# Stage-boundary waits of the macaron kernel recounted from a base of one, with several tensor-engine waits merged

A Trainium2 kernel in raw Bass, reviewed for correctness before it was run.

## The reference

~~~python
import numpy as np
import jax
import jax.numpy as jnp
def _softmax(x, axis=-1):
    return jax.nn.softmax(x, axis=axis)
def _gelu(x):
    return jax.nn.gelu(x, approximate=True)
def _silu(x):
    return jax.nn.silu(x)
def _sigmoid(x):
    return jax.nn.sigmoid(x)
def _layernorm(x, axis=-1, eps=1e-05):
    m = jnp.mean(x, axis=axis, keepdims=True)
    v = jnp.var(x, axis=axis, keepdims=True)
    return (x - m) / jnp.sqrt(v + eps)
def _scatter_add(tgt, idx, src, axis=0):
    return tgt.at[idx].add(src)
def _segment_sum(src, seg, n):
    return jax.ops.segment_sum(src, seg, n)
kernel_name = 'mk_macaron_d1_jaxref_r8_d8ef2b'
def setup_inputs(seed: int=0):
    np.random.seed(seed)
    _w = jnp.asarray
    def _L0_attn_setup():
        import jax, jax.numpy as jnp
        import numpy as np
        D_MODEL = 128
        N_HEADS = 16
        D_HEAD = D_MODEL // N_HEADS
        BATCH = 2
        SEQ = 256
        key = jax.random.key(seed)
        ks = jax.random.split(key, 5)
        s = 1.0 / np.sqrt(D_MODEL)
        return {'x': jax.random.normal(ks[0], (BATCH, SEQ, D_MODEL), dtype=jnp.float32), 'W_qkv': jax.random.normal(ks[1], (3 * D_MODEL, D_MODEL), dtype=jnp.float32) * s, 'b_qkv': jax.random.normal(ks[2], (3 * D_MODEL,), dtype=jnp.float32) * 0.01, 'W_out': jax.random.normal(ks[3], (D_MODEL, D_MODEL), dtype=jnp.float32) * s, 'b_out': jax.random.normal(ks[4], (D_MODEL,), dtype=jnp.float32) * 0.01}
    _L0_attn_in = _L0_attn_setup()
    def _L0_ffn_setup():
        import jax, jax.numpy as jnp
        import numpy as np
        B, S, D = (2, 256, 128)
        H, E, P, K = (8, 8, 128, 2)
        SCALE = 1.0 / np.sqrt(P)
        def _get_sel_gate(x, w, route_scale):
            logits = jnp.einsum('bsd,ed->bse', x, w).astype(jnp.float32)
            raw = logits.reshape(x.shape[0], x.shape[1], H, E)
            probs = jax.nn.sigmoid(raw)
            vals, idx = jax.lax.top_k(probs, K)
            vals = vals / jnp.clip(vals.sum(-1, keepdims=True), 1e-09)
            vals = vals * route_scale
            gate = (jax.nn.one_hot(idx, E, dtype=vals.dtype) * vals[..., None]).sum(-2)
            return gate
        key = jax.random.key(seed)
        ks = jax.random.split(key, 8)
        std = 1.0 / np.sqrt(D)
        return {'x': jax.random.normal(ks[0], (B, S, D), jnp.float32), 'q_w': jax.random.normal(ks[1], (H * P, D), jnp.float32) * std, 'k_w': jax.random.normal(ks[2], (H * P, D), jnp.float32) * std, 'v_w': jax.random.normal(ks[3], (H * E, D, P), jnp.float32) * std, 'o_w': jax.random.normal(ks[4], (H * E, P, D), jnp.float32) * (1.0 / np.sqrt(H * P)), 'sel_v_w': jax.random.normal(ks[5], (H * E, D), jnp.float32) * std, 'sel_o_w': jax.random.normal(ks[6], (H * E, D), jnp.float32) * std, 'route_scale': jnp.ones((1,), jnp.float32)}
    _L0_ffn_in = _L0_ffn_setup()
    _d = {'L0_attn_x': _L0_attn_in['x'], 'L0_attn_W_qkv': _L0_attn_in['W_qkv'], 'L0_attn_b_qkv': _L0_attn_in['b_qkv'], 'L0_attn_W_out': _L0_attn_in['W_out'], 'L0_attn_b_out': _L0_attn_in['b_out'], 'L0_ffn_q_w': _L0_ffn_in['q_w'], 'L0_ffn_k_w': _L0_ffn_in['k_w'], 'L0_ffn_v_w': _L0_ffn_in['v_w'], 'L0_ffn_o_w': _L0_ffn_in['o_w'], 'L0_ffn_sel_v_w': _L0_ffn_in['sel_v_w'], 'L0_ffn_sel_o_w': _L0_ffn_in['sel_o_w'], 'L0_ffn_route_scale': _L0_ffn_in['route_scale']}
    _x0 = _d['L0_attn_x']
    _d['L0_attn_x'] = jax.random.normal(jax.random.fold_in(jax.random.key(seed), 1), (4, 512, 128), dtype=_x0.dtype)
    del _x0
    return _d
def reference(L0_attn_x, L0_attn_W_qkv, L0_attn_b_qkv, L0_attn_W_out, L0_attn_b_out, L0_ffn_q_w, L0_ffn_k_w, L0_ffn_v_w, L0_ffn_o_w, L0_ffn_sel_v_w, L0_ffn_sel_o_w, L0_ffn_route_scale):
    def _L0_attn_ref(x, W_qkv, b_qkv, W_out, b_out):
        import jax, jax.numpy as jnp
        import numpy as np
        D_MODEL = 128
        N_HEADS = 16
        D_HEAD = D_MODEL // N_HEADS
        BATCH = 2
        SEQ = 256
        b, s, d = x.shape
        qkv = x @ W_qkv.T + b_qkv
        qkv = qkv.reshape(b, s, N_HEADS, 3 * D_HEAD)
        q = qkv[..., :D_HEAD]
        k = qkv[..., D_HEAD:2 * D_HEAD]
        v = qkv[..., 2 * D_HEAD:]
        scale = np.sqrt(D_HEAD).astype(np.float32)
        scores = jnp.einsum('bqhd,bkhd->bhqk', q, k) / scale
        attn = jax.nn.softmax(scores, axis=-1)
        out = jnp.einsum('bhqk,bkhd->bqhd', attn, v)
        out = out.reshape(b, s, d)
        return out @ W_out.T + b_out
    def _L0_ffn_ref(x, q_w, k_w, v_w, o_w, sel_v_w, sel_o_w, route_scale):
        import jax, jax.numpy as jnp
        import numpy as np
        B, S, D = (2, 256, 128)
        H, E, P, K = (8, 8, 128, 2)
        SCALE = 1.0 / np.sqrt(P)
        def _get_sel_gate(x, w, route_scale):
            logits = jnp.einsum('bsd,ed->bse', x, w).astype(jnp.float32)
            raw = logits.reshape(x.shape[0], x.shape[1], H, E)
            probs = jax.nn.sigmoid(raw)
            vals, idx = jax.lax.top_k(probs, K)
            vals = vals / jnp.clip(vals.sum(-1, keepdims=True), 1e-09)
            vals = vals * route_scale
            gate = (jax.nn.one_hot(idx, E, dtype=vals.dtype) * vals[..., None]).sum(-2)
            return gate
        rs = route_scale[0]
        gate_v = _get_sel_gate(x, sel_v_w, rs)
        gate_o = _get_sel_gate(x, sel_o_w, rs)
        q = jnp.einsum('bsd,hpd->bhsp', x, q_w.reshape(H, P, D))
        k = jnp.einsum('bsd,hpd->bhsp', x, k_w.reshape(H, P, D))
        xv = jnp.einsum('bsd,hedp->bshep', x, v_w.reshape(H, E, D, P))
        v = jnp.einsum('bshep,bshe->bhsp', xv, gate_v)
        att = jax.nn.softmax(jnp.einsum('bhqp,bhkp->bhqk', q, k) * SCALE, axis=-1)
        ctx = jnp.einsum('bhqk,bhkp->bqhp', att, v)
        weighted = ctx[:, :, :, None, :] * gate_o[..., None]
        out = jnp.einsum('bshep,hepd->bsd', weighted, o_w.reshape(H, E, P, D))
        return out
    x = L0_attn_x
    x = x + 0.5 * _L0_ffn_ref(_layernorm(x, axis=-1), L0_ffn_q_w, L0_ffn_k_w, L0_ffn_v_w, L0_ffn_o_w, L0_ffn_sel_v_w, L0_ffn_sel_o_w, L0_ffn_route_scale)
    x = x + _L0_attn_ref(_layernorm(x, axis=-1), L0_attn_W_qkv, L0_attn_b_qkv, L0_attn_W_out, L0_attn_b_out)
    x = x + 0.5 * _L0_ffn_ref(_layernorm(x, axis=-1), L0_ffn_q_w, L0_ffn_k_w, L0_ffn_v_w, L0_ffn_o_w, L0_ffn_sel_v_w, L0_ffn_sel_o_w, L0_ffn_route_scale)
    return x
_drawn_inputs = setup_inputs
def setup_inputs(seed=0):
    import zlib
    import numpy as np
    out = dict(_drawn_inputs(seed))
    spreads = {}
    factors = {'L0_attn_b_qkv': 5.929, 'L0_attn_b_out': 5.428}
    for name, (base, spread) in spreads.items():
        noise = np.random.default_rng([zlib.crc32(name.encode()), seed]).standard_normal(out[name].shape)
        drawn = base * np.exp(spread * noise) if base else spread * noise
        out[name] = jnp.asarray(drawn.astype(out[name].dtype))
    for name, factor in factors.items():
        out[name] = (out[name] * factor).astype(out[name].dtype)
    return out
~~~

## The kernel before

This version passed the check below.

Parts that the change does not touch are left out, as marked.

~~~python
from contextlib import ExitStack
import numpy as np
import concourse.bass as bass
from concourse import mybir
F32 = mybir.dt.float32
F32R = mybir.dt.float32r
ALU = mybir.AluOpType
ACT = mybir.ActivationFunctionType
AX = mybir.AxisListType
B, S, D = 4, 512, 128
P = 128
QT = S // P
H, E = 8, 8
HE = H * E
G = 4
NH, DH = 16, 8
NG, GH = 4, 4
R = 32
LN_EPS = 1e-5
FFN_SCALE = 1.0 / float(np.sqrt(P))
MHA_SCALE = 1.0 / float(np.sqrt(DH))
UNITS = H * QT
MU = NG * QT * GH
# ... lines 24 to 41 left out
def macaron_kernel(nc, x, W_qkv, b_qkv, W_out, b_out, q_w, k_w, v_w, o_w, sel_v_w, sel_o_w, route_scale, out):
    ctx = ExitStack()
    with ctx:
        def sb(name, shape, dt=F32, at=ctx):
            return at.enter_context(nc.sbuf_tensor(name, shape, dt))
        def sem(name):
            return ctx.enter_context(nc.semaphore(name))
# ... lines 49 to 71 left out
        mv = sb("mv", [P, QT, 2])
        tick = sb("tick", [P, 1])
        ve = sb("ve", [P, QT])
        rstd = sb("rstd", [P, QT])
        xT = sb("xT", [D, S])
# ... lines 77 to 116 left out
        bank = [ctx.enter_context(nc.psum_tensor(f"bank{i}", [P, 512], F32)) for i in range(8)]
# ... lines 118 to 121 left out
        names = """x_first x_rest small_in raw_free ones_set ident_set pool_own dve_own act_own
            tr_small mh_mm mh_scaled setup_rows rows_mm sel_ready act_setup
            mv_ready rstd_ready xn_ready xt_mm xt_ready lg_mm lg_exp prep_done
            q_mm q_hi q_lo s_mm s_min s_exp t_mm pt_act pt_dve av_mm c_hi c_lo gn_ready
            v0_mm v1_mm o0_mm o1_mm v_act v_dve o_act o_dve v_fold o_acc x_ffn
            mv_mm vext_ready qk_mm qkf_ready qk_ready ms_mm m_max m_exp mt_mm mpt_act mpt_dve
            mav_mm ot_ready ott_mm on_ready ont_mm ont_ready proj_mm x_mha stored""".split()
        s = {n: sem(n) for n in names}
        class Sems: pass
        Z = Sems()
        Z.__dict__.update(s)
        experts_in = [sem(f"experts_in{i}") for i in range(4)]
        x_v = x.rearrange("b (t p) d -> p (b t) d", p=P)
        out_v = out.rearrange("b (t p) d -> p (b t) d", p=P)
        wv_v = v_w.rearrange("n d p -> d n p")
        wo_v = o_w.rearrange("n p d -> p n d")
        SMALL = 9 * 16
        block = ctx.enter_context(nc.Block())
        @block.sync
        def _(sp):
            sp.dma_start(xs[:, 0:QT, :], x_v[:, 0:QT, :]).then_inc(Z.x_first, 16)
            sp.dma_start(selraw[0:HE, :], sel_v_w).then_inc(Z.small_in, 16)
            sp.dma_start(selraw[HE:2 * HE, :], sel_o_w).then_inc(Z.small_in, 16)
            sp.dma_start(qraw[:], q_w.rearrange("(h p) d -> p h d", p=P)).then_inc(Z.small_in, 16)
            sp.dma_start(kraw[:], k_w.rearrange("(h p) d -> p h d", p=P)).then_inc(Z.small_in, 16)
            sp.dma_start(wraw[:], W_qkv.rearrange("(t p) d -> p t d", p=P)).then_inc(Z.small_in, 16)
            sp.dma_start(woraw[:], W_out).then_inc(Z.small_in, 16)
            sp.dma_start(braw[:], b_qkv.rearrange("(a n) -> a n", a=1)).then_inc(Z.small_in, 16)
            sp.dma_start(bout[:], b_out.rearrange("(a n) -> a n", a=1)).then_inc(Z.small_in, 16)
            sp.dma_start(rsraw[:], route_scale.rearrange("(a n) -> a n", a=1)).then_inc(Z.small_in, 16)
            for n in range(2 * H):
                if n >= 4:
                    sp.wait_ge(Z.raw_free, n - 3)
                src = (wv_v, wo_v)[n % 2][:, (n // 2) * E:(n // 2 + 1) * E, :]
                sp.dma_start(raw[:, n % 4], src).then_inc(experts_in[n % 4], 16)
            sp.dma_start(xs[:, QT:, :], x_v[:, QT:, :]).then_inc(Z.x_rest, 16)
            with sp.Fori(0, B) as b:
                sp.wait_ge(Z.x_ffn, b + (B + 1))
                sp.dma_start(out_v[:, bass.ts(b, QT), :], xs[:, bass.ts(b, QT), :]).then_inc(Z.stored, 16)
            sp.wait_ge(Z.stored, 16 * B)
        @block.tensor
        def _(pe):
            mm, tr = nc.tensor.matmul, nc.tensor.transpose
            def split3(o, hi, lo, rhi, rlo):
                mm(o, hi, rhi, start=True, stop=False)
                mm(o, hi, rlo, start=False, stop=False)
                return mm(o, lo, rhi, start=False, stop=True)
            def prep_transpose(n, free):
                pe.wait_ge(Z.xn_ready, n + 1)
                free()
                for k in range(QT):
                    last = tr(qc[:, k * P:(k + 1) * P], xn[:, k, :], ident[:])
                last.then_inc(Z.xt_mm, 1)
            def prep_logits(n):
                pe.wait_ge(Z.xt_ready, n + 1)
                for k in range(QT):
                    last = mm(qc[:, k * P:(k + 1) * P], xT[:, k * P:(k + 1) * P], selT[:], start=True, stop=True)
                last.then_inc(Z.lg_mm, 1)
            pe.wait_ge(Z.small_in, SMALL)
            pe.wait_ge(Z.ident_set, 1)
            tr(bank[0][:, 0:P], selraw[:], ident[:])
            tr(bank[0][:, P:2 * P], woraw[:], ident[:]).then_inc(Z.tr_small, 1)
            for t in range(3):
                last = tr(bank[1][:, t * P:(t + 1) * P], wraw[:, t, :], ident[:])
            last.then_inc(Z.tr_small, 1)
            for h in range(H):
                last = mm(bank[2 + h // 4][:, (h % 4) * P:(h % 4 + 1) * P], qraw[:, h, :], kraw[:, h, :],
                          start=True, stop=True)
            last.then_inc(Z.mh_mm, 1)
            pe.wait_ge(Z.ones_set, 1)
            pe.wait_ge(Z.setup_rows, 1)
            for c in range(2 * NG + 2):
                mm(bank[4][:, c:c + 1], brow[0:1, c, :], ones[0:1, 0:1], start=True, stop=True)
            mm(bank[5][:, 0:NH * DH], ones[0:1, :], bvrow[0:1, :], start=True, stop=True)
            mm(bank[5][:, P:P + 1], ones[0:1, :], rsraw[0:1, :], start=True, stop=True).then_inc(Z.rows_mm, 1)
            prep_transpose(0, lambda: None)
            pe.wait_ge(Z.sel_ready, 1)
            prep_logits(0)
            def ffn_stage(f, b):
                n = 4 * f + b
                t = 8 * f + b
                q, s_, u = 8 * n, UNITS * n, UNITS * n
                def query(h):
                    pe.wait_ge(Z.c_lo, q + h - 1) if h >= 2 else None
                    split3(qc[:], mh[:, 0, h, :], mh[:, 1, h, :], xhl[:, 0, :], xhl[:, 1, :]).then_inc(Z.q_mm, 1)
                def score(h, k):
# ... lines 208 to 210 left out
                    if i >= 2:
                        pe.wait_ge(Z.s_exp, s_ + i - 1)
                    c = slice(k * P, (k + 1) * P)
                    split3(sbk[i % 2][:], qhl[:, 0, c], qhl[:, 1, c], xhl[:, 0, :], xhl[:, 1, :]).then_inc(Z.s_mm, 1)
# ... lines 215 to 219 left out
                            pe.wait_ge(free, u + i)
                        e = slice(h * E + half * G, h * E + (half + 1) * G)
                        split3(gb[half][:], xhl[:, 0, c], xhl[:, 1, c], wv[:, 0, e, :], wv[:, 1, e, :]).then_inc(done, 1)
                def transposes(h, k):
                    i = QT * h + k
                    pe.wait_ge(Z.s_exp, s_ + i + 1)
                    if i >= 1:
                        pe.wait_ge((Z.pt_act, Z.pt_dve)[(i - 1) % 2], 16 * n + (i - 1) // 2 + 1)
                    for c in range(QT):
                        last = tr(tb[:, c * P:(c + 1) * P], pp[:, i % 2, c * P:(c + 1) * P], ident[:])
                    last.then_inc(Z.t_mm, 1)
                def context(h):
                    pe.wait_ge(Z.pt_act, 16 * n + 2 * h + 2)
                    pe.wait_ge(Z.pt_dve, 16 * n + 2 * h + 2)
                    pe.wait_ge(Z.v_fold, u + QT * (h + 1))
                    if h < H - 1:
                        pe.wait_ge(Z.q_lo, q + h + 2)
                    for c in range(QT):
                        last = mm(qc[:], vv[:, h % 2, c, :], pt[:, c, :], start=(c == 0), stop=(c == QT - 1))
                    last.then_inc(Z.av_mm, 1)
                def outputs(h, k):
                    i = QT * h + k
                    c = slice(k * P, (k + 1) * P)
                    if k == 0:
                        pe.wait_ge(Z.c_lo, q + h + 1)
                    for half, (done, free) in enumerate(((Z.o0_mm, Z.o_act), (Z.o1_mm, Z.o_dve))):
                        if i >= 1:
                            pe.wait_ge(free, u + i)
                        e = slice(h * E + half * G, h * E + (half + 1) * G)
                        split3(gb[2 + half][:], chl[:, 0, c], chl[:, 1, c], wo[:, 0, e, :], wo[:, 1, e, :]).then_inc(done, 1)
                pe.wait_ge(Z.prep_done, t + 1)
                pe.wait_ge(Z.s_exp, s_)
                pe.wait_ge(Z.o_act, u)
                pe.wait_ge(Z.o_dve, u)
                pe.wait_ge(Z.c_lo, q)
                query(0)
                for k in range(QT):
                    values(0, k)
                for h in range(H):
                    for k in range(QT):
                        score(h, k)
                        if h < H - 1:
                            if k == QT - 1:
                                query(h + 1)
                            values(h + 1, k)
                        if k >= 1:
                            transposes(h, k - 1)
                        if h >= 1:
                            outputs(h - 1, k)
                        if (h, k) == (3, 0):
                            prep_transpose(t + 1, lambda: pe.wait_ge(Z.c_lo, q + 3))
                        if (h, k) == (3, 2):
                            prep_logits(t + 1)
                            pe.wait_ge(Z.lg_exp, t + 2)
                    transposes(h, QT - 1)
                    context(h)
                for k in range(QT):
                    outputs(H - 1, k)
            def mha_stage(b):
                t = B + b
                m = MU * b
                def stack(g):
                    for c, w in enumerate((wqs, wks)):
                        n = 2 * g + c
                        if n >= 1:
                            pe.wait_ge(Z.qkf_ready, 2 * NG * b + n)
                        mm(qc[:], w[:, g, :], xT[:], start=True, stop=True).then_inc(Z.qk_mm, 1)
                def score(i):
                    g, k, j = i // (QT * GH), i // GH % QT, i % GH
# ... lines 289 to 293 left out
                    mm(bank[j][:], qk[r, g % 2, 0, k * P:(k + 1) * P], qk[r, g % 2, 1, :],
                       start=True, stop=True).then_inc(Z.ms_mm, 1)
                def transposes(i):
                    pe.wait_ge(Z.m_exp, m + i + 1)
                    if i >= 2:
                        pe.wait_ge((Z.mpt_act, Z.mpt_dve)[i % 2], MU // 2 * b + i // 2)
                    for c in range(QT):
                        last = tr(sbk[i % 2][:, c * P:(c + 1) * P], pm[:, i % GH, c * P:(c + 1) * P], ident[:])
                    last.then_inc(Z.mt_mm, 1)
                def context(g, k):
                    a = QT * g + k
                    pe.wait_ge(Z.mpt_act, MU // 2 * b + GH // 2 * (a + 1))
                    pe.wait_ge(Z.mpt_dve, MU // 2 * b + GH // 2 * (a + 1))
                    if k == 0 and g == 0:
                        pe.wait_ge(Z.vext_ready, b + 1)
                    if k == 0 and g >= 1:
                        pe.wait_ge(Z.ot_ready, NG * b + g)
                    for c in range(QT):
                        for j in range(GH):
                            last = mm(tb[R * j:R * j + R, k * P:(k + 1) * P], vext[:, c, GH * g + j, :],
                                      ptm[:, j, c, :], start=(c == 0), stop=(c == QT - 1), skip_group_check=True)
                    last.then_inc(Z.mav_mm, 1)
                def out_transposes(g):
                    pe.wait_ge(Z.ot_ready, NG * b + g + 1)
                    if g < NG - 1:
                        pe.wait_ge(Z.qkf_ready, 2 * NG * b + 2 * min(g + 2, NG))
                    for k in range(QT):
                        last = tr(qc[:, k * P:(k + 1) * P], oT[:, k * P:(k + 1) * P], ident[:])
                    last.then_inc(Z.ott_mm, 1)
                pe.wait_ge(Z.xt_ready, t + 1)
                pe.wait_ge(Z.lg_exp, t + 1)
                if True:
                    pe.wait_ge(Z.o_act, B * UNITS)
                    pe.wait_ge(Z.o_dve, B * UNITS)
                    pe.wait_ge(Z.c_lo, B * H)
                pe.wait_ge(Z.x_mha, b)
                for k in range(QT):
                    last = mm(qc[:, k * P:(k + 1) * P], xT[:, k * P:(k + 1) * P], wvT[:], start=True, stop=True)
                last.then_inc(Z.mv_mm, 1)
                pe.wait_ge(Z.vext_ready, b + 1)
                stack(0)
                LEAD = 3
                for i in range(LEAD):
                    score(i)
                for i in range(MU):
                    g, u = i // (QT * GH), i % (QT * GH)
                    if i + LEAD < MU:
                        score(i + LEAD)
                    transposes(i)
                    if i % GH == 0 and i >= GH:
                        a = i // GH - 1
                        context(a // QT, a % QT)
                    if g >= 1 and u == 3:
                        out_transposes(g - 1)
                    if g < NG - 1 and u == 6:
                        if g >= 1:
                            pe.wait_ge(Z.on_ready, NG * b + g)
                        stack(g + 1)
                    if g == NG - 1 and u == 6:
                        prep_transpose(t + 1, lambda: pe.wait_ge(Z.on_ready, NG * b + NG - 1))
                    if g == NG - 1 and u == 9:
# ... lines 355 to 363 left out
                for k in range(QT):
                    o = sbk[1][:, k * P:(k + 1) * P]
                    mm(o, oT[:, k * P:(k + 1) * P], woT[:], start=True, stop=False)
                    last = mm(o, ones[0:1, :], bout[0:1, :], start=False, stop=True)
                last.then_inc(Z.proj_mm, 1)
            with pe.Fori(0, B) as b:
# ... lines 370 to 375 left out
        def _(act):
# ... lines 377 to 395 left out
            def ffn_stage(f, b):
                n = 4 * f + b
                t = 8 * f + b
                q, u = 8 * n, UNITS * n
                def query(h):
                    act.wait_ge(Z.q_mm, q + h + 1)
# ... lines 402 to 414 left out
                def softmax(h, k):
                    i = QT * h + k
                    act.wait_ge(Z.s_min, u + i + 1)
                    if i >= 2:
                        act.wait_ge(Z.t_mm, u + i - 1)
                    activation(pp[:, i % 2, :], sbk[i % 2][:], ACT.Exp, bias=nmin[:, h % 2, k:k + 1], scale=-1.0,
                               accum_out=den[:, h % 2, k:k + 1]).then_inc(Z.s_exp, 1)
                def copy_pt(h, k):
                    i = QT * h + k
                    act.wait_ge(Z.t_mm, u + i + 1)
                    if k == 0 and h >= 1:
                        act.wait_ge(Z.av_mm, q + h)
                    activation(pt[:, :, k * P:(k + 1) * P], tb[:].rearrange("p (c q) -> p c q", c=QT),
                               ACT.Copy).then_inc(Z.pt_act, 1)
                def outputs(h, k):
                    i = QT * h + k
                    act.wait_ge(Z.o0_mm, u + i + 1)
                    if k == 0:
                        act.wait_ge(Z.gn_ready, q + h + 1)
                    if h >= 1 and i - QT >= 2:
                        act.wait_ge(Z.o_acc, (UNITS - QT) * n + i - QT - 1)
                    o = acc[:, k, :] if h == 0 else ot[:, i % 2, :]
                    for e in range(G):
                        last = activation(o[:, e * D:(e + 1) * D], gb[2][:, e * D:(e + 1) * D], ACT.Copy,
                                          scale=gn[:, h % 2, k, e:e + 1])
                    last.then_inc(Z.o_act, 1)
                act.wait_ge(Z.prep_done, t + 1)
                act.wait_ge(Z.x_ffn, n)
                if f == 1:
                    act.wait_ge(Z.x_mha, B)
                query(0)
                for k in range(QT):
                    values(0, k)
                for h in range(H):
                    for k in range(QT):
                        softmax(h, k)
                        if h < H - 1:
                            if k == QT - 1:
                                query(h + 1)
                            values(h + 1, k)
                        if k % 2 == 1:
                            copy_pt(h, k - 1)
                        if h >= 1:
                            outputs(h - 1, k)
                        if (h, k) == (3, 0):
                            prep(t + 1)
                        if (h, k) == (3, 2):
                            prep_exp(t + 1)
                    context(h)
                for k in range(QT):
                    outputs(H - 1, k)
            def mha_stage(b):
                t = B + b
                m = MU * b
                def stack(g):
                    for c in range(2):
                        n = 2 * g + c
                        act.wait_ge(Z.qk_mm, 2 * NG * b + n + 1)
                        if n >= 2:
                            act.wait_ge(Z.qk_ready, 2 * NG * b + n - 1)
                        activation(qkf[:, c, :], qc[:], ACT.Identity,
                                   bias=bst[:, c * NG + g:c * NG + g + 1]).then_inc(Z.qkf_ready, 1)
                def softmax(i):
                    act.wait_ge(Z.m_max, m + i + 1)
                    if i >= GH:
                        act.wait_ge(Z.mt_mm, m + i - GH + 1)
                    activation(pm[:, i % GH, :], bank[i % GH][:], ACT.Exp,
                               bias=mmax[:, i % GH:i % GH + 1], scale=-1.0).then_inc(Z.m_exp, 1)
                def copy_pt(i):
                    act.wait_ge(Z.mt_mm, m + i + 1)
                    if i >= GH:
                        act.wait_ge(Z.mav_mm, QT * NG * b + i // GH)
                    activation(ptm[:, i % GH, :, :].rearrange("p c q -> p (c q)"), sbk[i % 2][:],
                               ACT.Copy).then_inc(Z.mpt_act, 1)
                def copy_out(g):
                    act.wait_ge(Z.mav_mm, QT * NG * b + QT * (g + 1))
                    if g >= 1:
                        act.wait_ge(Z.ott_mm, NG * b + g)
                    activation(oT[:], tb[:], ACT.Copy).then_inc(Z.ot_ready, 1)
                act.wait_ge(Z.x_ffn, B)
                act.wait_ge(Z.x_mha, b)
                stack(0)
                for i in range(MU):
                    g, u = i // (QT * GH), i % (QT * GH)
                    softmax(i)
                    if i % 2 == 1:
                        copy_pt(i - 1)
                    if g >= 1 and u == 1:
                        copy_out(g - 1)
                    if g < NG - 1 and u == 7:
                        stack(g + 1)
                    if g == NG - 1 and u == 7:
                        prep(t + 1)
                    if g == NG - 1 and u == 10:
                        prep_exp(t + 1)
                copy_out(NG - 1)
                act.wait_ge(Z.ont_mm, b + 1)
                activation(oT[:], sbk[0][:], ACT.Copy).then_inc(Z.ont_ready, 1)
            with act.Fori(0, B) as b:
                ffn_stage(0, b)
            with act.Fori(0, B) as b:
                mha_stage(b)
            with act.Fori(0, B) as b:
                ffn_stage(1, b)
        @block.vector
        def _(dve):
            v = nc.vector
            own = Chain(dve, Z.dve_own)
            PREP = 12 + 3 * (E - 1)
            FFN_OWN = PREP + H
            MHA_OWN = PREP + 3 * NG
            def normalise(n, nb):
                for k in range(QT):
                    last = v.bn_stats(st[:, k, :], xs[:, nb * QT + k, :])
                own.link(last)
                v.memset(tick[:], 0.0)
                for k in range(QT):
                    last = v.bn_aggr(mv[:, k, :], st[:, k, :])
# ... lines 533 to 538 left out
            def gates(n):
# ... lines 540 to 548 left out
                M = QT * 2 * H
                own.link(v.tensor_tensor(cmp_[:], cnt[:], thr[:].unsqueeze(1).to_broadcast([P, M, E]), ALU.is_lt))
                own.link(v.tensor_tensor(pr, pr, cmp_[:], ALU.mult))
                own.link(v.tensor_reduce(gsum[:], pr, AX.X, ALU.add))
                own.link(v.tensor_scalar_max(gsum[:], gsum[:], 1e-9))
                own.link(v.reciprocal(gsum[:], gsum[:]))
                own.link(v.tensor_tensor(gsum[:].rearrange("p (t g) -> p t g", t=QT),
                                         gsum[:].rearrange("p (t g) -> p t g", t=QT),
                                         rsb[:].unsqueeze(1).to_broadcast([P, QT, 2 * H]), ALU.mult))
                own.link(v.tensor_tensor(pr, pr,
                                         gsum[:].unsqueeze(2).to_broadcast([P, M, E]), ALU.mult))
            def commit(free):
                free()
                v.tensor_copy(gate[:].rearrange("p t d -> p (t d)"), xn[:].rearrange("p t d -> p (t d)"))
                own.link(v.tensor_copy(xhl[:, 0, :], xT[:]))
                v.tensor_tensor(xhl[:, 1, :], xT[:], xhl[:, 0, :].bitcast(F32), ALU.subtract).then_inc(Z.prep_done, 1)
            v.memset(ones[:], 1.0)
            v.memset(ph[:], -0.5)
            v.memset(eps[:], LN_EPS)
            v.memset(wqs[:], 0.0)
            v.memset(wks[:], 0.0)
            for e in range(E):
                v.memset(thr[:, e:e + 1], float(e - (E - 3)))
            own.link(v.memset(brow[:], 0.0))
            v.tensor_copy(ones[:], ones[:]).then_inc(Z.ones_set, 1)
            dve.wait_ge(Z.x_first, 16)
            normalise(0, 0)
            dve.wait_ge(Z.small_in, SMALL)
            heads = braw[:].rearrange("p (h c) -> p h c", h=NH)
            for r in range(3):
                c = slice(DH * r, DH * r + DH)
                v.tensor_scalar_mul(brow[0:1, 0:NG, :].rearrange("p g (j r) -> p (g j) r", j=GH)[:, :, c],
                                    heads[:, :, 0:DH], -MHA_SCALE)
                v.tensor_copy(brow[0:1, NG:2 * NG, :].rearrange("p g (j r) -> p (g j) r", j=GH)[:, :, c],
                              heads[:, :, DH:2 * DH])
            v.memset(brow[0:1, 2 * NG, :].rearrange("p (j r) -> p j r", j=GH)[:, :, 2 * DH:3 * DH], -1.0)
            v.memset(brow[0:1, 2 * NG + 1, :].rearrange("p (j r) -> p j r", j=GH)[:, :, DH:2 * DH], -1.0)
            v.tensor_copy(bvrow[:].rearrange("p (h c) -> p h c", h=NH), heads[:, :, 2 * DH:3 * DH]).then_inc(Z.setup_rows, 1)
            dve.wait_ge(Z.tr_small, 2)
            v.tensor_copy(selT[:], bank[0][:, 0:P]).then_inc(Z.sel_ready, 1)
            v.tensor_copy(woT[:], bank[0][:, P:2 * P])
            wh = bank[1][:, 0:3 * P].rearrange("p (h c) -> p h c", h=NH)
            for r in range(3):
                c = slice(DH * r, DH * r + DH)
                v.tensor_scalar_mul(wqs[:].rearrange("p g (j r) -> p (g j) r", j=GH)[:, :, c], wh[:, :, 0:DH], -MHA_SCALE)
                v.tensor_copy(wks[:].rearrange("p g (j r) -> p (g j) r", j=GH)[:, :, c], wh[:, :, DH:2 * DH])
            v.tensor_copy(wvT[:].rearrange("p (h c) -> p h c", h=NH), wh[:, :, 2 * DH:3 * DH])
            dve.wait_ge(Z.rows_mm, 1)
            v.tensor_copy(bst[:], bank[4][:, 0:2 * NG + 2])
            v.tensor_copy(bvb[:], bank[5][:, 0:NH * DH])
            v.tensor_copy(rsb[:, 0:H], bank[5][:, P:P + 1].to_broadcast([P, H]))
# ... lines 600 to 612 left out
            def ffn_stage(f, b):
                n = 4 * f + b
                t = 8 * f + b
                q, u = 8 * n, UNITS * n
                nb = (b + 1) % B
                def query(h):
                    dve.wait_ge(Z.q_hi, q + h + 1)
                    v.tensor_tensor(qhl[:, 1, :], qc[:], qhl[:, 0, :].bitcast(F32), ALU.subtract).then_inc(Z.q_lo, 1)
                def context(h):
                    dve.wait_ge(Z.c_hi, q + h + 1)
                    v.tensor_tensor(chl[:, 1, :], qc[:], chl[:, 0, :].bitcast(F32), ALU.subtract).then_inc(Z.c_lo, 1)
                def row_max(h, k):
                    i = QT * h + k
# ... lines 626 to 635 left out
                    last.then_inc(Z.v_dve, 1)
                def outputs(h, k):
                    i = QT * h + k
                    dve.wait_ge(Z.o1_mm, u + i + 1)
                    dve.wait_ge(Z.o_act, u + i + 1)
                    if k == 0:
                        dve.wait_ge(Z.gn_ready, q + h + 1)
                    row = acc[:, k, :] if h == 0 else ot[:, i % 2, :]
                    for e in range(G):
                        o = row[:, e * D:(e + 1) * D]
                        last = v.scalar_tensor_tensor(o, gb[3][:, e * D:(e + 1) * D],
                                                      gn[:, h % 2, k, G + e:G + e + 1], o, ALU.mult, ALU.add)
                    last.then_inc(Z.o_dve, 1)
                def copy_pt(h, k):
                    i = QT * h + k
                    dve.wait_ge(Z.t_mm, u + i + 1)
                    v.tensor_copy(pt[:, :, k * P:(k + 1) * P], tb[:].rearrange("p (c q) -> p c q", c=QT))\
                        .then_inc(Z.pt_dve, 1)
                def output_gates(h):
                    dve.wait_ge(Z.s_exp, u + QT * (h + 1))
                    own.link(v.reciprocal(rden[:, h % 2, :], den[:, h % 2, :]))
                    v.tensor_tensor(gn[:, h % 2, :, :], gate[:, :, HE + h * E:HE + (h + 1) * E],
                                             rden[:, h % 2, :].unsqueeze(2).to_broadcast([P, QT, E]), ALU.mult)\
                        .then_inc(Z.gn_ready, 1)
                if f == 1:
                    dve.wait_ge(Z.x_mha, B)
                query(0)
                for k in range(QT):
                    values(0, k)
                for h in range(H):
                    for k in range(QT):
                        row_max(h, k)
                        if h < H - 1:
                            if k == QT - 1:
                                query(h + 1)
                            values(h + 1, k)
                        if k == 2:
                            copy_pt(h, 1)
                        if h >= 1:
                            outputs(h - 1, k)
                        if (h, k) == (1, 0):
                            dve.wait_ge(Z.x_ffn, n)
                            normalise(t + 1, nb)
                        if (h, k) == (3, 3):
                            gates(t + 1)
                    copy_pt(h, QT - 1)
                    output_gates(h)
                    context(h)
                commit(lambda: dve.wait_ge(Z.gn_ready, q + H))
                for k in range(QT):
                    outputs(H - 1, k)
            def mha_stage(b):
                t = B + b
                m = MU * b
                nb = (b + 1) % B
                def stack(g):
                    for c in range(2):
                        dve.wait_ge(Z.qkf_ready, 2 * NG * b + 2 * g + c + 1)
                        if g >= 2:
                            dve.wait_ge(Z.ms_mm, m + QT * GH * (g - 1))
                        o = qk[:, g % 2, c, :]
                        own.link(v.tensor_copy(o, qkf[:, c, :]))
                        v.scalar_tensor_tensor(o, o.bitcast(F32), bst[:, 2 * NG + c:2 * NG + c + 1], qkf[:, c, :],
                                               ALU.mult, ALU.add).then_inc(Z.qk_ready, 1)
                def row_max(i):
                    dve.wait_ge(Z.ms_mm, m + i + 1)
                    v.tensor_reduce(mmax[:, i % GH:i % GH + 1], bank[i % GH][:], AX.X, ALU.min).then_inc(Z.m_max, 1)
                def copy_pt(i):
                    dve.wait_ge(Z.mt_mm, m + i + 1)
                    if i >= GH:
                        dve.wait_ge(Z.mav_mm, QT * NG * b + i // GH)
                    v.tensor_copy(ptm[:, i % GH, :, :].rearrange("p c q -> p (c q)"), sbk[i % 2][:])\
                        .then_inc(Z.mpt_dve, 1)
                def over_sums(g):
                    dve.wait_ge(Z.ott_mm, NG * b + g + 1)
                    o = qc[:].rearrange("p (k j r) -> p k j r", k=QT, j=GH)
                    own.link(v.reciprocal(mrd[:], o[:, :, :, DH]))
                    v.tensor_tensor(oN[:, :, GH * g:GH * g + GH, :], o[:, :, :, 0:DH],
                                    mrd[:].unsqueeze(3).to_broadcast([P, QT, GH, DH]), ALU.mult).then_inc(Z.on_ready, 1)
                dve.wait_ge(Z.x_ffn, B)
                v.memset(vext[:, :, :, DH:DH + 1], 1.0)
                v.memset(vext[:, :, :, DH + 1:R], 0.0)
                dve.wait_ge(Z.mv_mm, b + 1)
                v.tensor_tensor(vext[:, :, :, 0:DH], qc[:].rearrange("p (k h c) -> p k h c", k=QT, h=NH),
                                bvb[:].rearrange("p (h c) -> p h c", h=NH).unsqueeze(1).to_broadcast([P, QT, NH, DH]),
                                ALU.add).then_inc(Z.vext_ready, 1)
                stack(0)
                for i in range(MU):
                    g, u = i // (QT * GH), i % (QT * GH)
                    row_max(i)
                    if i % 2 == 0 and i >= 2:
                        copy_pt(i - 1)
                    if g >= 1 and u == 4:
                        over_sums(g - 1)
                    if g < NG - 1 and u == 8:
                        stack(g + 1)
                    if g == 2 and u == 12:
                        normalise(t + 1, nb)
                    if g == NG - 1 and u == 11:
                        gates(t + 1)
                copy_pt(MU - 1)
                over_sums(NG - 1)
                commit(lambda: None)
                dve.wait_ge(Z.proj_mm, b + 1)
                xb = xs[:, bass.ts(b, QT), :]
                v.tensor_tensor(xb, xb, sbk[1][:].rearrange("p (k d) -> p k d", k=QT), ALU.add).then_inc(Z.x_mha, 1)
            with dve.Fori(0, B) as b:
                own.enter(b, FFN_OWN)
                ffn_stage(0, b)
            own.leave(B)
            with dve.Fori(0, B) as b:
                own.enter(b, MHA_OWN)
                mha_stage(b)
            own.leave(B)
            with dve.Fori(0, B) as b:
                own.enter(b, FFN_OWN)
                ffn_stage(1, b)
            own.leave(B)
        @block.gpsimd
        def _(pool):
            g_ = nc.gpsimd
            own = Chain(pool, Z.pool_own)
            PREP = 1
            def rstd_(n):
                pool.wait_ge(Z.mv_ready, n + 1)
                own.link(g_.tensor_tensor(ve[:], mv[:, :, 1], eps[:], ALU.add))
                g_.tensor_tensor(rstd[:], ve[:], ph[:], ALU.pow).then_inc(Z.rstd_ready, 1)
            own.link(g_.memset(ident[:], 0.0))
            g_.affine_select(out=ident[:], in_=ident[:], compare_op=ALU.not_equal, fill=1.0, base=0,
                             pattern=[[-1, P]], channel_multiplier=1).then_inc(Z.ident_set, 1)
            pool.wait_ge(Z.ones_set, 1)
            rstd_(0)
            def ffn_stage(f, b):
                n = 4 * f + b
                t = 8 * f + b
                u = UNITS * n
                def fold_values(h, k):
                    i = QT * h + k
                    pool.wait_ge(Z.v_dve, u + i + 1)
                    a = vt[:, i % 2, :]
                    own.link(g_.tensor_tensor(a[:, 0:2 * P], a[:, 0:2 * P], a[:, 2 * P:4 * P], ALU.add))
                    if k == 0 and h >= 2:
                        pool.wait_ge(Z.av_mm, 8 * n + h - 1)
                    g_.tensor_tensor(vv[:, h % 2, k, :], a[:, 0:P], a[:, P:2 * P], ALU.add).then_inc(Z.v_fold, 1)
                def add_outputs(h, k):
                    i = QT * h + k
                    pool.wait_ge(Z.o_dve, u + i + 1)
                    g_.tensor_tensor(acc[:, k, :], acc[:, k, :], ot[:, i % 2, :], ALU.add).then_inc(Z.o_acc, 1)
                for k in range(QT):
                    fold_values(0, k)
                for h in range(H):
                    for k in range(QT):
                        if h < H - 1:
                            fold_values(h + 1, k)
                        if h >= 2:
                            add_outputs(h - 1, k)
                        if (h, k) == (1, 0):
                            rstd_(t + 1)
                for k in range(QT):
                    add_outputs(H - 1, k)
                pool.wait_ge(Z.o_acc, (UNITS - QT) * (n + 1))
                own.link(g_.tensor_tensor(acc[:, :, 0:2 * D], acc[:, :, 0:2 * D], acc[:, :, 2 * D:4 * D], ALU.add))
                own.link(g_.tensor_tensor(acc[:, :, 0:D], acc[:, :, 0:D], acc[:, :, D:2 * D], ALU.add))
                xb = xs[:, bass.ts(b, QT), :]
                g_.tensor_tensor(xb, xb, acc[:, :, 0:D], ALU.add).then_inc(Z.x_ffn, 1)
            FFN_OWN = UNITS + PREP + 2
            with pool.Fori(0, B) as b:
# ... lines 803 to 813 left out
_INS = ["L0_attn_x", "L0_attn_W_qkv", "L0_attn_b_qkv", "L0_attn_W_out", "L0_attn_b_out", "L0_ffn_q_w", "L0_ffn_k_w",
        "L0_ffn_v_w", "L0_ffn_o_w", "L0_ffn_sel_v_w", "L0_ffn_sel_o_w", "L0_ffn_route_scale"]
def kernel(**inputs):
# ... lines 817 to 820 left out
    for name in _INS:
        a = np.ascontiguousarray(inputs[name])
        arrays[f"in_{name}"] = a
        args.append(nc.dram_tensor(f"in_{name}", a.shape, mybir.dt.from_np(a.dtype), kind="ExternalInput").ap())
    out = nc.dram_tensor("out_x", (B, S, D), F32, kind="ExternalOutput").ap()
# ... lines 826 to 829 left out
~~~

## The change

The counters `x_ffn` and `x_mha` each receive one increment during setup, so every wait on them at a stage boundary has a positive target even in the first loop trip. The tensor engine's start-of-stage waits on `s_exp`, `o_act`, `o_dve` and `c_lo` are dropped, because later waits or the previous stage already imply them. The output banks are protected by one wait on `x_ffn` at the first output of a stage. All existing waits on the two counters move up by one, and the arithmetic does not change.

~~~diff
--- before.py
+++ after.py
@@ -155,9 +155,9 @@
                 src = (wv_v, wo_v)[n % 2][:, (n // 2) * E:(n // 2 + 1) * E, :]
                 sp.dma_start(raw[:, n % 4], src).then_inc(experts_in[n % 4], 16)
             sp.dma_start(xs[:, QT:, :], x_v[:, QT:, :]).then_inc(Z.x_rest, 16)
             with sp.Fori(0, B) as b:
-                sp.wait_ge(Z.x_ffn, b + (B + 1))
+                sp.wait_ge(Z.x_ffn, b + (B + 2))
                 sp.dma_start(out_v[:, bass.ts(b, QT), :], xs[:, bass.ts(b, QT), :]).then_inc(Z.stored, 16)
             sp.wait_ge(Z.stored, 16 * B)
         @block.tensor
         def _(pe):
@@ -241,18 +241,18 @@
                     i = QT * h + k
                     c = slice(k * P, (k + 1) * P)
                     if k == 0:
                         pe.wait_ge(Z.c_lo, q + h + 1)
+                    if i == 0:
+                        pe.wait_ge(Z.x_ffn, n + 1)
                     for half, (done, free) in enumerate(((Z.o0_mm, Z.o_act), (Z.o1_mm, Z.o_dve))):
                         if i >= 1:
                             pe.wait_ge(free, u + i)
                         e = slice(h * E + half * G, h * E + (half + 1) * G)
                         split3(gb[2 + half][:], chl[:, 0, c], chl[:, 1, c], wo[:, 0, e, :], wo[:, 1, e, :]).then_inc(done, 1)
                 pe.wait_ge(Z.prep_done, t + 1)
-                pe.wait_ge(Z.s_exp, s_)
-                pe.wait_ge(Z.o_act, u)
-                pe.wait_ge(Z.o_dve, u)
-                pe.wait_ge(Z.c_lo, q)
+                if f == 1:
+                    pe.wait_ge(Z.x_mha, B + 1)
                 query(0)
                 for k in range(QT):
                     values(0, k)
                 for h in range(H):
@@ -321,13 +321,11 @@
                         last = tr(qc[:, k * P:(k + 1) * P], oT[:, k * P:(k + 1) * P], ident[:])
                     last.then_inc(Z.ott_mm, 1)
                 pe.wait_ge(Z.xt_ready, t + 1)
                 pe.wait_ge(Z.lg_exp, t + 1)
-                if True:
-                    pe.wait_ge(Z.o_act, B * UNITS)
-                    pe.wait_ge(Z.o_dve, B * UNITS)
-                    pe.wait_ge(Z.c_lo, B * H)
-                pe.wait_ge(Z.x_mha, b)
+                pe.wait_ge(Z.prep_done, t + 1)
+                pe.wait_ge(Z.x_ffn, B + 1)
+                pe.wait_ge(Z.x_mha, b + 1)
                 for k in range(QT):
                     last = mm(qc[:, k * P:(k + 1) * P], xT[:, k * P:(k + 1) * P], wvT[:], start=True, stop=True)
                 last.then_inc(Z.mv_mm, 1)
                 pe.wait_ge(Z.vext_ready, b + 1)
@@ -438,11 +436,11 @@
                         last = activation(o[:, e * D:(e + 1) * D], gb[2][:, e * D:(e + 1) * D], ACT.Copy,
                                           scale=gn[:, h % 2, k, e:e + 1])
                     last.then_inc(Z.o_act, 1)
                 act.wait_ge(Z.prep_done, t + 1)
-                act.wait_ge(Z.x_ffn, n)
+                act.wait_ge(Z.x_ffn, n + 1)
                 if f == 1:
-                    act.wait_ge(Z.x_mha, B)
+                    act.wait_ge(Z.x_mha, B + 1)
                 query(0)
                 for k in range(QT):
                     values(0, k)
                 for h in range(H):
@@ -490,10 +488,10 @@
                     act.wait_ge(Z.mav_mm, QT * NG * b + QT * (g + 1))
                     if g >= 1:
                         act.wait_ge(Z.ott_mm, NG * b + g)
                     activation(oT[:], tb[:], ACT.Copy).then_inc(Z.ot_ready, 1)
-                act.wait_ge(Z.x_ffn, B)
-                act.wait_ge(Z.x_mha, b)
+                act.wait_ge(Z.x_ffn, B + 1)
+                act.wait_ge(Z.x_mha, b + 1)
                 stack(0)
                 for i in range(MU):
                     g, u = i // (QT * GH), i % (QT * GH)
                     softmax(i)
@@ -570,8 +568,9 @@
             for e in range(E):
                 v.memset(thr[:, e:e + 1], float(e - (E - 3)))
             own.link(v.memset(brow[:], 0.0))
             v.tensor_copy(ones[:], ones[:]).then_inc(Z.ones_set, 1)
+            v.memset(tick[:], 0.0).then_inc(Z.x_mha, 1)
             dve.wait_ge(Z.x_first, 16)
             normalise(0, 0)
             dve.wait_ge(Z.small_in, SMALL)
             heads = braw[:].rearrange("p (h c) -> p h c", h=NH)
@@ -657,9 +656,9 @@
                     v.tensor_tensor(gn[:, h % 2, :, :], gate[:, :, HE + h * E:HE + (h + 1) * E],
                                              rden[:, h % 2, :].unsqueeze(2).to_broadcast([P, QT, E]), ALU.mult)\
                         .then_inc(Z.gn_ready, 1)
                 if f == 1:
-                    dve.wait_ge(Z.x_mha, B)
+                    dve.wait_ge(Z.x_mha, B + 1)
                 query(0)
                 for k in range(QT):
                     values(0, k)
                 for h in range(H):
@@ -673,9 +672,9 @@
                             copy_pt(h, 1)
                         if h >= 1:
                             outputs(h - 1, k)
                         if (h, k) == (1, 0):
-                            dve.wait_ge(Z.x_ffn, n)
+                            dve.wait_ge(Z.x_ffn, n + 1)
                             normalise(t + 1, nb)
                         if (h, k) == (3, 3):
                             gates(t + 1)
                     copy_pt(h, QT - 1)
@@ -711,9 +710,9 @@
                     o = qc[:].rearrange("p (k j r) -> p k j r", k=QT, j=GH)
                     own.link(v.reciprocal(mrd[:], o[:, :, :, DH]))
                     v.tensor_tensor(oN[:, :, GH * g:GH * g + GH, :], o[:, :, :, 0:DH],
                                     mrd[:].unsqueeze(3).to_broadcast([P, QT, GH, DH]), ALU.mult).then_inc(Z.on_ready, 1)
-                dve.wait_ge(Z.x_ffn, B)
+                dve.wait_ge(Z.x_ffn, B + 1)
                 v.memset(vext[:, :, :, DH:DH + 1], 1.0)
                 v.memset(vext[:, :, :, DH + 1:R], 0.0)
                 dve.wait_ge(Z.mv_mm, b + 1)
                 v.tensor_tensor(vext[:, :, :, 0:DH], qc[:].rearrange("p (k h c) -> p k h c", k=QT, h=NH),
@@ -762,8 +761,9 @@
                 g_.tensor_tensor(rstd[:], ve[:], ph[:], ALU.pow).then_inc(Z.rstd_ready, 1)
             own.link(g_.memset(ident[:], 0.0))
             g_.affine_select(out=ident[:], in_=ident[:], compare_op=ALU.not_equal, fill=1.0, base=0,
                              pattern=[[-1, P]], channel_multiplier=1).then_inc(Z.ident_set, 1)
+            g_.memset(ve[:], 0.0).then_inc(Z.x_ffn, 1)
             pool.wait_ge(Z.ones_set, 1)
             rstd_(0)
             def ffn_stage(f, b):
                 n = 4 * f + b
~~~

## The check

The check is the build for the chip, then a run in the instruction-level simulator with its race detector on. The run must end, and the outputs must be finite and agree with the reference within bounds. The ways it can end:

A. it passes
B. a data race: two accesses to the same memory (SBUF, PSUM or DRAM) that nothing orders, a PSUM bank conflict among them
C. a semaphore race: a wait that different increments can meet, or an increment or clear that is not ordered with a wait and can change what the wait sees
D. deadlock or hang: instructions wait on each other for ever, whether the build finds the cycle, the simulator stops, or the run times out
E. NaN or inf turns up in an output or on the way
F. wrong values: finite, but they differ from the reference by more than the check allows
G. a read of memory that was never written or still holds another tile's data, or an access out of bounds
H. the build refuses the kernel: no space, an operand or instruction that the hardware rules do not allow, or a check of the builder such as low-precision accumulation
I. the chip stops the program with an error

## The review, before the run

**Counts.** `x_ffn` receives 1 from `g_.memset(ve[:], 0.0).then_inc(Z.x_ffn, 1)`, then 1 per FFN stage. It reads n+1 before stage n and n+2 after it.
- ACT, DVE and PE wait for `n + 1`. MHA waits for `B + 1` = 5, which is four stages plus the base.
- SP waits for `b + (B + 2)`, at most 9, and the total is 1+8 = 9.
- `x_mha` is 1 after setup and b+2 after trip b. The waits `b + 1` and `B + 1` match.
- `prep_done` is 1 after setup and 5 after the first FFN loop. MHA trip 0 asks for t+1 = 5, and FFN f=1 asks for 9 after MHA brings it to 9.

**Dropped PE waits, FFN to FFN.**
- `qc`: `outputs(H-1, 0)` already waited for `c_lo` at q+8, and DVE's low part follows ACT's high part. Safe.
- `sbk`: `transposes(H-1, QT-1)` already waited for all 32 `s_exp` of the stage. Safe.
- `gb[2]`, `gb[3]`: Pool's last `add_outputs` waits for `o_dve`, which waits for `o_act`. `x_ffn` follows, and `pe.wait_ge(Z.x_ffn, n + 1)` stands before the first overwrite. Safe.
- `gb[0]`, `gb[1]`, `tb`: `context(H-1)` waits for `v_fold`, `pt_act` and `pt_dve`. Unchanged.

**Into, within and out of MHA.** `x_ffn >= B + 1` covers the output banks. `x_mha >= b + 1` covers DVE's read of `sbk[1]` in the previous trip. For f=1, `x_mha >= B + 1` covers the last trip. `lg_exp` is still waited for.

**Deadlock.** Both setup increments depend on nothing later. Pool's end of stage n-1 needs only PE work that precedes stage n in program order. ACT already waited for the same event at stage start.

**Setup writes.** The two dummy memsets reuse live scratch, so each needs an order against the next writer of that scratch.
- DVE: `v.memset(tick[:], 0.0).then_inc(Z.x_mha, 1)` is followed by `bn_stats` and `own.link(last)`, then the memset of `tick` in `normalise`. Assuming the link waits on its own increment, in-order completion puts the first memset before the second. Safe.
- Pool: `g_.memset(ve[:], 0.0)` is followed by `pool.wait_ge(Z.ones_set, 1)`, then by `rstd_(0)`, which waits for `mv_ready` and runs `own.link(g_.tensor_tensor(ve[:], mv[:, :, 1], eps[:], ALU.add))`. Both write all of `ve`.
  - `ones_set` and the first `mv_ready` come from DVE, which in the shown code has waited for nothing from Pool by then.
  - The memset is not linked, and Pool never waits for `x_ffn` here. The link on the add comes after the second write.
  - Only program order on Pool separates these two writes.

**Does program order suffice?** The kernel treats an engine's own order as insufficient. It links read-after-write pairs. It also guards a write-after-read on DVE: `commit(lambda: dve.wait_ge(Z.gn_ready, q + H))` waits for DVE's own read of `gate` before overwriting it. The Trainium skill's GPSIMD Engine Reference says consecutive Pool instructions are not a barrier between cores. Each core does write its own partitions in order, so the values would be right on the chip. A detector that counts only semaphore order would still report write against write on `ve`.

**Other points.** Shapes and dtypes of the memsets are ordinary. No new memory is allocated and the numerics are untouched. Increments of each counter come from one engine, with self-waits between the first and second. The remaining risk is a wait on these counters in omitted lines; the line counts leave little room for one.

The place that deserves the least trust is `g_.memset(ve[:], 0.0)` ahead of `rstd_(0)`. If the detector accepts in-order writes of one engine, the version passes.

A 0.40, B 0.52, C 0.03, D 0.02, E 0.00, F 0.01, G 0.01, H 0.01, I 0.00

Forecast: B

## The result

The version failed with a data race.

~~~text
RaceCondition: Single-core race (core 0)
WRITE(ve) without proper synchronization with prior op WRITE(ve) which is Pool instruction #8, but this WRITE is only synchronized with Pool instructions through #5.
Prior Instruction I-7980 :  PL Memset out=[dt.float32@ve_set:[[4, 128], [1, 4]]] mode=Const constant=0  update:S[x_ffn]++1
Current Instruction I-7983 :  PL TensorTensor wait:S[mv_ready]>=1 out=[dt.float32@ve_set:[[4, 128], [1, 4]]] in=[dt.float32@mv_set+1:[[8, 128], [2, 4]], dt.float32@eps_set:[[4, 128], [1, 4]]] op=AluOpType.add  update:S[pool_own]++1
~~~

## The repair

A later version passed the same check. Against the failing version:

~~~diff
--- before.py
+++ after.py
@@ -65,18 +65,19 @@
         ph = sb("ph", [P, QT])
         eps = sb("eps", [P, QT])
         xn = sb("xn", [P, QT, D])
         cnt = sb("cnt", [P, QT * 2 * H, E])
         cmp_ = sb("cmp", [P, QT * 2 * H, E])
         gsum = sb("gsum", [P, QT * 2 * H])
         st = sb("st", [P, QT, 6])
         mv = sb("mv", [P, QT, 2])
         tick = sb("tick", [P, 1])
+        ptick = sb("ptick", [P, 1])
         ve = sb("ve", [P, QT])
         rstd = sb("rstd", [P, QT])
         xT = sb("xT", [D, S])
         xhl = sb("xhl", [D, 2, S], F32R)
         gate = sb("gate", [P, QT, 2 * HE])
         gn = sb("gn", [P, 2, QT, E])
         nmin = sb("nmin", [P, 2, QT])
         den = sb("den", [P, 2, QT])
         rden = sb("rden", [P, 2, QT])
@@ -563,19 +564,19 @@
             v.memset(ones[:], 1.0)
             v.memset(ph[:], -0.5)
             v.memset(eps[:], LN_EPS)
             v.memset(wqs[:], 0.0)
             v.memset(wks[:], 0.0)
             for e in range(E):
                 v.memset(thr[:, e:e + 1], float(e - (E - 3)))
             own.link(v.memset(brow[:], 0.0))
             v.tensor_copy(ones[:], ones[:]).then_inc(Z.ones_set, 1)
-            v.memset(tick[:], 0.0).then_inc(Z.x_mha, 1)
+            v.memset(gsum[:], 0.0).then_inc(Z.x_mha, 1)
             dve.wait_ge(Z.x_first, 16)
             normalise(0, 0)
             dve.wait_ge(Z.small_in, SMALL)
             heads = braw[:].rearrange("p (h c) -> p h c", h=NH)
             for r in range(3):
                 c = slice(DH * r, DH * r + DH)
                 v.tensor_scalar_mul(brow[0:1, 0:NG, :].rearrange("p g (j r) -> p (g j) r", j=GH)[:, :, c],
                                     heads[:, :, 0:DH], -MHA_SCALE)
                 v.tensor_copy(brow[0:1, NG:2 * NG, :].rearrange("p g (j r) -> p (g j) r", j=GH)[:, :, c],
@@ -756,19 +757,19 @@
             own = Chain(pool, Z.pool_own)
             PREP = 1
             def rstd_(n):
                 pool.wait_ge(Z.mv_ready, n + 1)
                 own.link(g_.tensor_tensor(ve[:], mv[:, :, 1], eps[:], ALU.add))
                 g_.tensor_tensor(rstd[:], ve[:], ph[:], ALU.pow).then_inc(Z.rstd_ready, 1)
             own.link(g_.memset(ident[:], 0.0))
             g_.affine_select(out=ident[:], in_=ident[:], compare_op=ALU.not_equal, fill=1.0, base=0,
                              pattern=[[-1, P]], channel_multiplier=1).then_inc(Z.ident_set, 1)
-            g_.memset(ve[:], 0.0).then_inc(Z.x_ffn, 1)
+            g_.memset(ptick[:], 0.0).then_inc(Z.x_ffn, 1)
             pool.wait_ge(Z.ones_set, 1)
             rstd_(0)
             def ffn_stage(f, b):
                 n = 4 * f + b
                 t = 8 * f + b
                 u = UNITS * n
                 def fold_values(h, k):
                     i = QT * h + k
                     pool.wait_ge(Z.v_dve, u + i + 1)
~~~

## Which parts matter

Each of these was run through the same check:

- only the part of the repair at lines 74 to 74 (from `ve = sb("ve", [P, QT])`) of the failing version: failed with a data race, as before
- only the part of the repair at lines 572 to 572 (from `v.memset(tick[:], 0.0).then_inc(Z.x_mha, 1)`) of the failing version: failed with a data race, as before
- the repair without its part at lines 572 to 572 (from `v.memset(tick[:], 0.0).then_inc(Z.x_mha, 1)`) of the failing version: passed the check
- the repair without its part at lines 765 to 765 (from `g_.memset(ve[:], 0.0).then_inc(Z.x_ffn, 1)`) of the failing version: failed with a data race, as before

## Why

The fault is the Pool engine's new setup increment, `g_.memset(ve[:], 0.0).then_inc(Z.x_ffn, 1)`. The memset is there only to carry the increment, but it writes `ve`, which is live scratch. The next Pool compute in code order is `rstd_(0)`, whose first instruction after its wait on `mv_ready` is `own.link(g_.tensor_tensor(ve[:], mv[:, :, 1], eps[:], ALU.add))`. That add writes the same bytes. The tool gives the same pattern, `ve_set:[[4, 128], [1, 4]]`, for both outputs.

Between the two writes Pool waits twice, and neither wait implies that the memset has finished.
- `pool.wait_ge(Z.ones_set, 1)` is met by DVE's copy of `ones`. In the shown code DVE has waited for nothing from Pool before it.
- `pool.wait_ge(Z.mv_ready, n + 1)` is met from DVE's `normalise(0, 0)`. In the shown code DVE has waited, its own links aside, only for the DMA on `x_first` before that call.

The memset's own completion is signalled on `x_ffn` alone, and Pool does not wait for `x_ffn` here. The `own.link` on the add names the add, not the memset. Only Pool's program order separates the writes, and the race detector does not accept it. The message says so: the prior write is Pool instruction #8, and the current write is "only synchronized with Pool instructions through #5". That fits the link on the earlier `ident` memset being the last one Pool waited for, though `Chain` is not printed and the numbering is not counted out here.

The cure is the part at line 765, which moves the dummy memset to `ptick`. It needs the allocation `ptick = sb("ptick", [P, 1])` at line 74. The runs decide this.
- The allocation alone still raced.
- The repair without line 765 still raced.
- The repair without line 572 passed, so the DVE change from `tick` to `gsum` has nothing to do with the failure.

In the DVE case, `bn_stats` and `own.link(last)` stand between the two memsets of `tick`. That run shows the arrangement is accepted.

Moving the write to `ptick` is a cure. No other shown line touches `ptick`, so the conflicting pair no longer exists. The failing version's recounted waits on `x_ffn` and `x_mha`, and its removed PE waits, stand unchanged in the passing version, so none of them caused this failure.

The same order could also come from `pool.wait_ge(Z.x_ffn, 1)` before `rstd_(0)`, not run. The evidence does not settle how the detector would treat other same-engine write pairs.

## On a chip

Harm on a chip is unlikely: the Trainium skill's GPSIMD Engine Reference says that each Pool core serves its own 16 partitions of every instruction and starts the next one after its share, so the same core issues both writes to any byte of `ve`. Nothing shown guarantees that the first write has landed by then. If the zeros did land after the add's result and before the `pow` reads `ve`, `rstd` would be computed from zero instead of from the variance plus `eps`, but no chip run is shown.

## The review in hindsight

The review was right in letter, line and cause. The deciding step was to take the two dummy memsets one at a time and ask what orders each against the next writer of its scratch. For DVE it found `own.link(last)` in between. For Pool it found that "The memset is not linked, and Pool never waits for `x_ffn` here", and then that "Only program order on Pool separates these two writes". The tool reported exactly this pair, and the run that kept the `tick` memset confirmed the other half.

It also checked that neither `ones_set` nor `mv_ready` brings order back to Pool through another engine, which is why the two intervening waits did not mislead it.

Its 0.40 for a pass rested on one open question: whether the detector accepts in-order writes of one engine. It had evidence against that in the kernel's own guards, such as `commit(lambda: dve.wait_ge(Z.gn_ready, q + H))`. The remark that "the values would be right on the chip" goes further than anything shown.

## What to carry to other kernels

When an instruction is added only to carry a semaphore increment, treat its destination as a real write and look for the accesses to those bytes before and after it, on the same engine too. Here the detector did not accept two writes by the Pool queue without a wait on the first one's completion between them, and waits met by another engine did not help because that engine had not waited for the first write. A scratch tile that is written once and that nothing else touches leaves no such pair to order, as in the repair.
